# Re-timing of the per-batch slot schedule: projection, statistics and output jobs, with the DMA, Vector and GpSimd steps that follow them

A Trainium2 kernel in raw Bass, reviewed for correctness before it was run.

## The reference

~~~python
import numpy as np
import jax
import jax.numpy as jnp
def _softmax(x, axis=-1):
    return jax.nn.softmax(x, axis=axis)
def _gelu(x):
    return jax.nn.gelu(x, approximate=True)
def _silu(x):
    return jax.nn.silu(x)
def _sigmoid(x):
    return jax.nn.sigmoid(x)
def _layernorm(x, axis=-1, eps=1e-05):
    m = jnp.mean(x, axis=axis, keepdims=True)
    v = jnp.var(x, axis=axis, keepdims=True)
    return (x - m) / jnp.sqrt(v + eps)
def _scatter_add(tgt, idx, src, axis=0):
    return tgt.at[idx].add(src)
def _segment_sum(src, seg, n):
    return jax.ops.segment_sum(src, seg, n)
kernel_name = 'mk_conv_seq_d1_conv_nchw512_r2_6f6ea7'
def setup_inputs(seed: int=0):
    np.random.seed(seed)
    _w = jnp.asarray
    def _rec_inputs():
        import jax
        import jax.numpy as jnp
        _gk = jax.random.key(seed)
        x = 7.22e-05 + 1 * jax.random.normal(jax.random.fold_in(_gk, 1), (4, 256, 32, 32), jnp.float32)
        return x
    x = _rec_inputs()
    def _L0_conv_setup():
        import jax, jax.numpy as jnp
        import numpy as np
        N_HEADS = 4
        N_GROUPS = 32
        EPS = 1e-05
        def _group_norm(x, w, b):
            bsz, c, h, wd = x.shape
            xg = x.reshape(bsz, N_GROUPS, c // N_GROUPS, h, wd)
            mean = xg.mean(axis=(2, 3, 4), keepdims=True)
            var = xg.var(axis=(2, 3, 4), keepdims=True)
            xg = (xg - mean) * jax.lax.rsqrt(var + EPS)
            x = xg.reshape(bsz, c, h, wd)
            return x * w[None, :, None, None] + b[None, :, None, None]
        def _conv1x1(x, w, b):
            return jnp.einsum('bchw,oc->bohw', x, w) + b[None, :, None, None]
        key = jax.random.key(seed)
        ks = jax.random.split(key, 6)
        c = 256
        x = jax.random.normal(ks[0], (4, c, 32, 32), dtype=jnp.float32)
        s = 1.0 / np.sqrt(c)
        wq = jax.random.normal(ks[1], (c, c), dtype=jnp.float32) * s
        wk = jax.random.normal(ks[2], (c, c), dtype=jnp.float32) * s
        wv = jax.random.normal(ks[3], (c, c), dtype=jnp.float32) * s
        wp = jax.random.normal(ks[4], (c, c), dtype=jnp.float32) * s
        zeros = jnp.zeros((c,), dtype=jnp.float32)
        return {'x': x, 'gn_w': jnp.ones((c,), dtype=jnp.float32), 'gn_b': zeros, 'wq': wq, 'bq': zeros, 'wk': wk, 'bk': zeros, 'wv': wv, 'bv': zeros, 'wp': wp, 'bp': zeros}
    _L0_conv_all = _L0_conv_setup()
    _L0_conv_in = {k: v for k, v in _L0_conv_all.items() if k in ('gn_w', 'gn_b', 'wq', 'bq', 'wk', 'bk', 'wv', 'bv', 'wp', 'bp')}
    del _L0_conv_all
    return {'x': x, 'L0_conv_gn_w': _L0_conv_in['gn_w'], 'L0_conv_gn_b': _L0_conv_in['gn_b'], 'L0_conv_wq': _L0_conv_in['wq'], 'L0_conv_bq': _L0_conv_in['bq'], 'L0_conv_wk': _L0_conv_in['wk'], 'L0_conv_bk': _L0_conv_in['bk'], 'L0_conv_wv': _L0_conv_in['wv'], 'L0_conv_bv': _L0_conv_in['bv'], 'L0_conv_wp': _L0_conv_in['wp'], 'L0_conv_bp': _L0_conv_in['bp']}
def reference(x, L0_conv_gn_w, L0_conv_gn_b, L0_conv_wq, L0_conv_bq, L0_conv_wk, L0_conv_bk, L0_conv_wv, L0_conv_bv, L0_conv_wp, L0_conv_bp):
    import jax
    import jax.numpy as jnp
    def _L0_conv_ref(x, gn_w, gn_b, wq, bq, wk, bk, wv, bv, wp, bp):
        import jax, jax.numpy as jnp
        import numpy as np
        N_HEADS = 4
        N_GROUPS = 32
        EPS = 1e-05
        def _group_norm(x, w, b):
            bsz, c, h, wd = x.shape
            xg = x.reshape(bsz, N_GROUPS, c // N_GROUPS, h, wd)
            mean = xg.mean(axis=(2, 3, 4), keepdims=True)
            var = xg.var(axis=(2, 3, 4), keepdims=True)
            xg = (xg - mean) * jax.lax.rsqrt(var + EPS)
            x = xg.reshape(bsz, c, h, wd)
            return x * w[None, :, None, None] + b[None, :, None, None]
        def _conv1x1(x, w, b):
            return jnp.einsum('bchw,oc->bohw', x, w) + b[None, :, None, None]
        bsz, c, h, wd = x.shape
        hd = c // N_HEADS
        hw = h * wd
        x_n = _group_norm(x, gn_w, gn_b)
        q = _conv1x1(x_n, wq, bq)
        k = _conv1x1(x_n, wk, bk)
        v = _conv1x1(x_n, wv, bv)
        def to_heads(t):
            return t.reshape(bsz, N_HEADS, hd, hw).transpose(0, 1, 3, 2)
        q, k, v = (to_heads(q), to_heads(k), to_heads(v))
        scale = hd ** (-0.5)
        attn = jnp.einsum('bhqd,bhkd->bhqk', q, k) * scale
        attn = jax.nn.softmax(attn, axis=-1)
        out = jnp.einsum('bhqk,bhkd->bhqd', attn, v)
        out = out.transpose(0, 1, 3, 2).reshape(bsz, c, h, wd)
        out = _conv1x1(out, wp, bp)
        return x + out
    def _gn(v, G=32, eps=1e-05):
        B_, C_, H_, W_ = v.shape
        g = v.reshape(B_, G, C_ // G, H_, W_)
        m = jnp.mean(g, axis=(2, 3, 4), keepdims=True)
        s = jnp.var(g, axis=(2, 3, 4), keepdims=True)
        return ((g - m) / jnp.sqrt(s + eps)).reshape(v.shape)
    def _ln_c(v, eps=1e-06):
        m = jnp.mean(v, axis=1, keepdims=True)
        s = jnp.var(v, axis=1, keepdims=True)
        return (v - m) / jnp.sqrt(s + eps)
    def _ln_t(v, eps=1e-05):
        m = jnp.mean(v, axis=-1, keepdims=True)
        s = jnp.var(v, axis=-1, keepdims=True)
        return (v - m) / jnp.sqrt(s + eps)
    def _to_tokens(v):
        B_, C_, H_, W_ = v.shape
        return v.reshape(B_, C_, H_ * W_).transpose(0, 2, 1)
    def _from_tokens(t, like):
        B_, C_, H_, W_ = like.shape
        return t.transpose(0, 2, 1).reshape(B_, C_, H_, W_)
    x = _L0_conv_ref(x, L0_conv_gn_w, L0_conv_gn_b, L0_conv_wq, L0_conv_bq, L0_conv_wk, L0_conv_bk, L0_conv_wv, L0_conv_bv, L0_conv_wp, L0_conv_bp)
    return x
_drawn_inputs = setup_inputs
def setup_inputs(seed=0):
    import zlib
    import numpy as np
    out = dict(_drawn_inputs(seed))
    spreads = {'L0_conv_gn_w': (1.0, 0.2),
     'L0_conv_gn_b': (0.0, 0.1),
     'L0_conv_bq': (0.0, 0.8),
     'L0_conv_bk': (0.0, 0.8),
     'L0_conv_bv': (0.0, 0.1),
     'L0_conv_bp': (0.0, 0.1)}
    factors = {}
    for name, (base, spread) in spreads.items():
        noise = np.random.default_rng([zlib.crc32(name.encode()), seed]).standard_normal(out[name].shape)
        drawn = base * np.exp(spread * noise) if base else spread * noise
        out[name] = jnp.asarray(drawn.astype(out[name].dtype))
    for name, factor in factors.items():
        out[name] = (out[name] * factor).astype(out[name].dtype)
    return out
~~~

## The kernel before

This version passed the check below.

~~~python
from contextlib import ExitStack
import concourse.bass as bass
from concourse import mybir
F32 = mybir.dt.float32
F16 = mybir.dt.float16
ALU = mybir.AluOpType
ACT = mybir.ActivationFunctionType
AX = mybir.AxisListType
def attention_block(nc, x, gn_w, gn_b, wq, bq, wk, bk, wv, bv, wp, bp, out):
    B, C, IH, IW = x.shape
    HW = IH * IW
    P = 128
    HEADS = 4
    D = C // HEADS
    GROUP = C // 32
    CT = C // P
    NK = HW // P
    HALF = HW // 2
    QT = HALF // P
    UNITS = HEADS * 2
    SPU = 4
    CPS = NK // SPU
    SLOTS = UNITS * SPU
    TOTAL = B * SLOTS
    LAG = 4
    TAIL = LAG + 9
    MX_AHEAD = 6
    MXJ = 2 * QT + 1
    PR = 8
    PV = D + 1
    EPS = 1e-5
    Z_SCALE = 512.0
    W_SCALE = 1024.0
    QKV_SCALE = 32.0
    M_SCALE = QKV_SCALE * QKV_SCALE
    O_SCALE = 128.0
    P_LOG = 8.317766166719343
    SM_SCALE = D ** -0.5
    x_v = x.rearrange("b (t p) h w -> b p t (h w)", p=P)
    out_v = out.rearrange("b (t p) h w -> b p t (h w)", p=P)
    JOBS = {0: ("k", 1, 1, 0), 1: ("y", 0, 0, -1), 2: ("q", 1, 1, 0), 3: ("v", 1, 0, 0), 4: ("mean", 0, 0, 1),
            5: ("o", 1, 1, -1), 6: ("var", 0, 0, 1), 8: ("y", 1, 0, -1), 9: ("y", 0, 1, -1), 10: ("y", 1, 1, -1),
            11: ("v", 1, 1, 0), 13: ("o", 0, 0, 0), 15: ("k", 0, 0, 1), 16: ("k", 0, 1, 1), 18: ("q", 0, 0, 1),
            20: ("q", 0, 1, 1), 22: ("v", 0, 0, 1), 23: ("o", 0, 1, 0), 24: ("v", 0, 1, 1), 26: ("k", 1, 0, 1),
            28: ("q", 1, 0, 1), 29: ("o", 1, 0, 0)}
    TAIL_JOBS = {0: ("y", 0, 0, -1), 3: ("y", 1, 0, -1), 5: ("o", 1, 1, -1), 7: ("y", 0, 1, -1), 8: ("y", 1, 1, -1)}
    FIRST_JOBS = [("k", 0, 0), ("k", 0, 1), ("q", 0, 0), ("q", 0, 1), ("k", 1, 0), ("q", 1, 0),
                  ("v", 0, 0), ("v", 0, 1)]
    LONG = ("k", "q", "v", "y")
    ctx = ExitStack()
    with ctx:
        def sb(name, shape, dt=F32):
            return ctx.enter_context(nc.sbuf_tensor(name, shape, dt))
        def sem(name):
            return ctx.enter_context(nc.semaphore(name))
        ident = sb("ident", [P, P])
        group_avg = sb("group_avg", [P, P])
        w_in = {n: sb(f"w_in_{n}", [P, CT, C]) for n in "kqvp"}
        wT = {n: sb(f"wT_{n}", [P, CT, C]) for n in "kqvp"}
        w_sc = {n: sb(f"w_sc_{n}", [P, CT, C]) for n in "kqvp"}
        w_hi = {n: sb(f"w_hi_{n}", [P, CT, C], F16) for n in "kqvp"}
        w_lo = {n: sb(f"w_lo_{n}", [P, CT, C], F16) for n in "kqvp"}
        vec_rows = sb("vec_rows", [6 * CT, P])
        vec_cols = sb("vec_cols", [P, 6 * CT])
        vec = {n: vec_cols[:, CT * m:CT * (m + 1)] for m, n in enumerate(("gn_w", "gn_b", "k", "q", "v", "p"))}
        gam_sc = sb("gam_sc", [P, CT])
        w_gnb = sb("w_gnb", [P, 3, CT])
        bias = {n: sb(f"bias_{n}", [P, CT]) for n in "kqvp"}
        bias_s = {n: sb(f"bias_s_{n}", [P, CT]) for n in "kq"}
        wp_bv = sb("wp_bv", [P, CT])
        xin = sb("xin", [P, CT, HW])
        bn = sb("bn", [P, CT, 2, 6])
        mv = sb("mv", [P, CT, 2])
        gmean = sb("gmean", [P, CT])
        dev = sb("dev", [P, CT])
        dev2 = sb("dev2", [P, CT])
        gvar = sb("gvar", [P, CT])
        veps = sb("veps", [P, CT])
        expo = sb("expo", [P, CT])
        eps = sb("eps", [P, CT])
        first_use = sb("first_use", [P, CT])
        rstd = sb("rstd", [P, CT])
        z_a = sb("z_a", [P, CT])
        z_hi = sb("z_hi", [P, CT, HW], F16)
        z_lo = sb("z_lo", [P, CT, HW], F16)
        e32 = {n: sb(f"e32_{n}", [P, 2, HALF]) for n in "kq"}
        kq_hi = {n: sb(f"st_hi_{n}", [P, HW], F16) for n in "kq"}
        kq_lo = {n: sb(f"st_lo_{n}", [P, HW], F16) for n in "kq"}
        k_both = sb("k_both", [P, HEADS, HW], F16)
        q_twice = sb("q_twice", [P, HEADS, HW], F16)
        k_one = sb("k_one", [D + 1, HEADS, HW], F16)
        q_max = sb("q_max", [D + 1, HEADS, HW], F16)
        v_hi = sb("v_hi", [P, CT, NK, 2, PV], F16)
        v_lo = sb("v_lo", [P, CT, NK, 2, D], F16)
        mx8 = sb("mx8", [P, 2, QT, 2])
        mx4 = sb("mx4", [P, 2, QT])
        shift_row = sb("shift_row", [QT, 2, P], F16)
        p32 = sb("p32", [P, SPU, CPS * HALF])
        p_hi = sb("p_hi", [P, PR, CPS, HALF], F16)
        p_lo = sb("p_lo", [P, PR, CPS, HALF], F16)
        rden = sb("rden", [P, 2, QT])
        o32 = sb("o32", [P, 2, QT, P])
        oT_hi = sb("oT_hi", [P, CT, HW], F16)
        oT_lo = sb("oT_lo", [P, CT, HW], F16)
        y32 = sb("y32", [P, CT, HW])
        xres = sb("xres", [P, CT, HW])
        def pb(name, n=1):
            return ctx.enter_context(nc.psum_tensor(name, [P, 512 * n], F32))
        st = [pb("st0", 2), pb("st1", 2)]
        mxb = [pb("mx0"), pb("mx1")]
        pv = pb("pv")
        gen = pb("gen")
        weight_banks = [st[0][:, 0:512], st[0][:, 512:1024], st[1][:, 0:512], mxb[0]]
        first_banks = [st[0][:, 0:512], st[0][:, 512:1024], st[1][:, 0:512], st[1][:, 512:1024],
                       st[0][:, 0:512], st[0][:, 512:1024], st[1][:, 0:512], st[1][:, 512:1024]]
        pv_v = pv[:, 0:QT * PV].rearrange("p (t n) -> p t n", n=PV)
        s_w = {n: sem(f"s_w_{n}") for n in "kqvp"}
        s_vec = sem("s_vec")
        s_xin = [sem(f"s_xin{t}") for t in range(CT)]
        s_xres = sem("s_xres")
        s_const = sem("s_const")
        s_cfill = sem("s_cfill")
        s_vecT = sem("s_vecT")
        s_cols = sem("s_cols")
        s_wT = sem("s_wT")
        s_gam = sem("s_gam")
        s_wraw = sem("s_wraw")
        s_wsc = sem("s_wsc")
        s_whi = sem("s_whi")
        s_wlo = sem("s_wlo")
        s_gnb = sem("s_gnb")
        s_gnb_v = sem("s_gnb_v")
        s_bias = sem("s_bias")
        s_wpbv = sem("s_wpbv")
        s_mv = sem("s_mv")
        s_gmean = sem("s_gmean")
        s_dev = sem("s_dev")
        s_gvar = sem("s_gvar")
        s_za = sem("s_za")
        s_z32 = sem("s_z32")
        s_zhi = sem("s_zhi")
        s_zlo = [sem(f"s_zlo{t}") for t in range(CT)]
        s_gen_full = sem("s_gen_full")
        s_e32 = {n: sem(f"s_e32_{n}") for n in "kq"}
        s_hi = {n: sem(f"s_hi_{n}") for n in "kqvo"}
        s_lo = {n: sem(f"s_lo_{n}") for n in "kqvo"}
        s_dup = {n: sem(f"s_dup_{n}") for n in "kq"}
        s_first = {n: [sem(f"s_first_{n}{h}") for h in range(2)] for n in "kq"}
        s_first_low = {n: sem(f"s_first_low_{n}") for n in "kq"}
        s_mx_full = sem("s_mx_full")
        s_mx_free = sem("s_mx_free")
        s_shift = sem("s_shift")
        s_shift_dma = sem("s_shift_dma")
        s_st = sem("s_st")
        s_exp = sem("s_exp")
        s_phi = sem("s_phi")
        s_plo_dve = sem("s_plo_dve")
        s_plo_pool = sem("s_plo_pool")
        s_pv = sem("s_pv")
        s_o32 = sem("s_o32")
        s_y = sem("s_y")
        s_yx = sem("s_yx")
        s_out = sem("s_out")
        s_ones = sem("s_ones")
        block = ctx.enter_context(nc.Block())
        def wait(eng, s, v):
            if v > 0:
                eng.wait_ge(s, v)
        def place(G):
            return divmod(G, SLOTS)
        def job_at(G):
            b, g = place(G)
            table = JOBS if b < B else TAIL_JOBS
            if G < 0 or g not in table:
                return None
            kind, i, j, rel = table[g]
            return (kind, i, j, b + rel) if 0 <= b + rel < B else None
        def tail_bank(G):
            return st[0][:, 0:512] if G == TOTAL + max(TAIL_JOBS) else gen
        def nth(i, j, b):
            return 4 * b + 2 * i + j
        def slot_of(G):
            return G if 0 <= G < TOTAL else None
        def maxima_at(G):
            U, n = divmod(G + MX_AHEAD, SPU)
            return (U, 2 * n) if U < B * UNITS else None
        def shift_at(G):
            return (G + 2) // SPU if G % SPU == 2 and (G + 2) // SPU < B * UNITS else None
        def long_at(G):
            todo = job_at(G)
            return todo is not None and todo[0] in LONG
        def unit(U):
            b, u = divmod(U, UNITS)
            return b, 2 * (u // 4) + u % 2, (u // 2) % 2
        def lo_on_dve(G):
            return G % SPU == 1
        def dve_lows(G):
            return sum(lo_on_dve(n) for n in range(G + 1))
        def wait_p_lo(eng, G):
            if lo_on_dve(G):
                wait(eng, s_plo_dve, dve_lows(G))
            else:
                wait(eng, s_plo_pool, G + 1 - dve_lows(G))
        def halves(j):
            return slice(j * HALF, (j + 1) * HALF)
        def v_rows(tile, i, j):
            return tile[:, i, 4 * j:4 * j + 4, :, 0:D].rearrange("p c h d -> p (c h) d")
        def p_of(tile, G):
            return tile[:, G % SPU, :].rearrange("p (c n) -> p c n", n=HALF)
        @block.sync
        def _(sp):
            for t in range(CT):
                sp.dma_start(xin[:, t, :], x_v[0, :, t, :]).then_inc(s_xin[t], 16)
            for n, w in (("v", wv), ("p", wp)):
                sp.dma_start(w_in[n][:, :, :], w.rearrange("(t p) c -> p t c", p=P)).then_inc(s_w[n], 16)
            def load_next(b, t):
                wait(sp, s_zlo[t], b)
                sp.dma_start(xin[:, t, :], x_v[b, :, t, :]).then_inc(s_xin[t], 16)
            def dup(n, p, b, h, signal):
                wait(sp, (s_lo if n == "k" else s_hi)[n], nth(p, 1, b) + 1)
                top, second = (k_both, kq_lo[n]) if n == "k" else (q_twice, kq_hi[n])
                rows = slice(h * D, (h + 1) * D)
                sp.dma_start(top[0:D, 2 * p + h, :], kq_hi[n][rows, :]).then_inc(signal, 16)
                sp.dma_start(top[D:P, 2 * p + h, :], second[rows, :]).then_inc(signal, 16)
            def dup_low(n, p, b, signal):
                wait(sp, s_lo[n], nth(p, 1, b) + 1)
                dst, src = (k_one, kq_hi[n]) if n == "k" else (q_max, kq_lo[n])
                for h in range(2):
                    sp.dma_start(dst[0:D, 2 * p + h, :], src[h * D:(h + 1) * D, :]).then_inc(signal, 16)
            def dup_all(n, p, b):
                for h in range(2):
                    dup(n, p, b, h, s_dup[n])
                dup_low(n, p, b, s_dup[n])
            def shift_to_row(U):
                _, head, half = unit(U)
                wait(sp, s_mx_free, MXJ * (U + 1))
                sp.dma_start(q_max[D:D + 1, head, halves(half)], shift_row[:, U % 2, :]).then_inc(s_shift_dma, 16)
            def store(b):
                for m in range(4):
                    i, j = m % 2, m // 2
                    wait(sp, s_yx, 4 * b + m + 1)
                    sp.dma_start(out_v[b, :, i, halves(j)], y32[:, i, halves(j)]).then_inc(s_out, 16)
            def slot(G):
                b, g = place(G)
                U = shift_at(G)
                if U is not None:
                    shift_to_row(U)
                if g == 2 and b < B:
                    dup_all("k", 1, b)
                if g == 4 and b < B:
                    dup_all("q", 1, b)
                if g == 12 and b > 0:
                    store(b - 1)
                if g in (15, 19) and b + 2 < B:
                    load_next(b + 2, (g - 15) // 4)
                if g == 23 and b < B:
                    wait(sp, s_yx, 4 * b)
                    sp.dma_start(xres[:, :, :], x_v[b]).then_inc(s_xres, 16)
                if g == 19 and b + 1 < B:
                    dup_all("k", 0, b + 1)
                if g == 22 and b + 1 < B:
                    dup_all("q", 0, b + 1)
            for n in "kq":
                for h in range(2):
                    dup(n, 0, 0, h, s_first[n][h])
            for n in "kq":
                dup_low(n, 0, 0, s_first_low[n])
            for t in range(CT):
                load_next(1, t)
            for n in "kq":
                for signal in (*s_first[n], s_first_low[n]):
                    sp.wait_ge(signal, 16 * 2)
                sp.sem_inc(s_dup[n], 16 * 6)
            shift_to_row(0)
            for G in range(TOTAL + TAIL):
                slot(G)
            sp.wait_ge(s_out, 16 * 4 * B)
        @block.tensor
        def _(pe):
            held = []
            def bank_empty():
                if not held:
                    return
                kind, i, j, b = held.pop()
                if kind in "kq":
                    wait(pe, s_e32[kind], nth(i, j, b) + 1)
                elif kind in "vo":
                    wait(pe, s_lo[kind], nth(i, j, b) + 1)
                elif kind == "y":
                    wait(pe, s_y, 4 * b + i + 2 * j + 1)
                else:
                    wait(pe, {"mean": s_gmean, "var": s_gvar, "gnb": s_gnb, "gnb_v": s_gnb_v, "wpbv": s_wpbv}[kind], b + 1)
            def parts(dst, lhs, rhs, first=True):
                for t in range(CT):
                    (lh, ll), (rh, rl) = lhs(t), rhs(t)
                    for n, (a, c) in enumerate(((lh, rh), (lh, rl), (ll, rh))):
                        yield nc.tensor.matmul(dst, a, c, start=first and t == 0 and n == 0,
                                               stop=t == CT - 1 and n == 2, skip_group_check=True)
            def job(kind, i, j, b, bank=gen):
                if kind in "kqv":
                    for t in range(CT):
                        wait(pe, s_zlo[t], b + 1)
                if kind == "mean":
                    wait(pe, s_mv, b + 1)
                if kind == "var":
                    wait(pe, s_dev, b + 1)
                if kind == "o":
                    wait(pe, s_o32, UNITS * b + 4 * i + 2 * j + 2)
                if kind == "y":
                    wait(pe, s_lo["o"], nth(1, j, b) + 1)
                if bank is gen:
                    bank_empty()
                half = halves(j)
                o = slice(i * P, (i + 1) * P)
                if kind in "kq":
                    for mm in parts(bank[:, :], lambda t: (w_hi[kind][:, t, o], w_lo[kind][:, t, o]),
                                    lambda t: (z_hi[:, t, half], z_lo[:, t, half])):
                        last = mm
                if kind == "v":
                    for c in range(4):
                        k = slice((4 * j + c) * P, (4 * j + c + 1) * P)
                        for mm in parts(bank[:, c * P:(c + 1) * P], lambda t: (z_hi[:, t, k], z_lo[:, t, k]),
                                        lambda t: (w_hi["v"][:, t, o], w_lo["v"][:, t, o]), first=c == 0):
                            last = mm
                if kind == "y":
                    for mm in parts(bank[:, :], lambda t: (w_hi["p"][:, t, o], w_lo["p"][:, t, o]),
                                    lambda t: (oT_hi[:, t, half], oT_lo[:, t, half])):
                        last = mm
                if kind == "o":
                    for q in range(QT):
                        last = nc.tensor.transpose(bank[:, q * P:(q + 1) * P], o32[:, j, q, :], ident[:, :])
                if kind == "mean":
                    last = nc.tensor.matmul(bank[:, 0:CT], group_avg[:, :], mv[:, :, 0], start=True, stop=True)
                if kind == "var":
                    last = nc.tensor.matmul(bank[:, 0:CT], group_avg[:, :], dev2[:, :], start=True, stop=True)
                last.then_inc(s_gen_full, 1)
                if bank is gen:
                    held.append((kind, i, j, b))
            def maximum(U, j):
                _, head, half = unit(U)
                wait(pe, s_mx_free, MXJ * U + j - 1)
                q = half * HALF + (j // 2) * P
                nc.tensor.matmul(mxb[(MXJ * U + j) % 2][:, :], q_twice[:, head, q:q + P],
                                 k_both[:, head, (j % 2) * 512:(j % 2 + 1) * 512],
                                 start=True, stop=True).then_inc(s_mx_full, 1)
            def shift_transpose(U):
                n = MXJ * U + MXJ - 1
                wait(pe, s_mx_free, n - 1)
                wait(pe, s_shift, U + 1)
                nc.tensor.transpose(mxb[n % 2][0:QT, 0:P], mx4[:, U % 2, :], ident[:, :]).then_inc(s_mx_full, 1)
            def scores(G):
                U, s = divmod(G, SPU)
                _, head, half = unit(U)
                q = halves(half)
                if s == 0:
                    wait(pe, s_shift_dma, 16 * (U + 1))
                wait(pe, s_exp, G - 1)
                for c in range(CPS):
                    k = slice((CPS * s + c) * P, (CPS * s + c + 1) * P)
                    dst = st[G % 2][:, c * HALF:(c + 1) * HALF]
                    nc.tensor.matmul(dst, k_both[:, head, k], q_twice[:, head, q], start=True, stop=False)
                    last = nc.tensor.matmul(dst, k_one[:, head, k], q_max[:, head, q], start=False, stop=True)
                last.then_inc(s_st, 1)
            def weigh(G):
                U, s = divmod(G, SPU)
                b, head, _ = unit(U)
                wait(pe, s_phi, G + 1)
                wait_p_lo(pe, G)
                if s == 0:
                    wait(pe, s_o32, U)
                    if U % 4 == 0:
                        wait(pe, s_lo["v"], U // 2 + 2)
                for c in range(CPS):
                    k = CPS * s + c
                    vh, vl = v_hi[:, head // 2, k, head % 2, :], v_lo[:, head // 2, k, head % 2, :]
                    for q in range(QT):
                        qs = slice(q * P, (q + 1) * P)
                        hi, lo = p_hi[:, G % PR, c, qs], p_lo[:, G % PR, c, qs]
                        nc.tensor.matmul(pv_v[:, q, :], hi, vh, start=k == 0 and q == 0,
                                         stop=False, skip_group_check=True)
                        nc.tensor.matmul(pv_v[:, q, 0:D], hi, vl, start=False, stop=False, skip_group_check=True)
                        last = nc.tensor.matmul(pv_v[:, q, :], lo, vh, start=False,
                                                stop=k == NK - 1, skip_group_check=True)
                last.then_inc(s_pv, 1)
            def slot(G):
                if G < TOTAL:
                    scores(G)
                done, top, todo, old = shift_at(G), maxima_at(G), job_at(G), slot_of(G - LAG)
                early = done is not None and long_at(G)
                if early:
                    job(*todo)
                if done is not None:
                    shift_transpose(done)
                if top:
                    U, n = top
                    if n == 0 and U % 4 == 0:
                        for kind in "kq":
                            wait(pe, s_dup[kind], 16 * 6 * (U // 4 + 1))
                    maximum(U, n)
                if todo and not early:
                    job(*todo, tail_bank(G))
                if early and old is not None:
                    weigh(old)
                if top:
                    maximum(U, n + 1)
                if old is not None and not early:
                    weigh(old)
            def transpose_weights(m, n):
                pe.wait_ge(s_w[n], 16)
                for t in range(CT):
                    for o in range(CT):
                        last = nc.tensor.transpose(weight_banks[m][:, t * C + o * P:t * C + (o + 1) * P],
                                                   w_in[n][:, o, t * P:(t + 1) * P], ident[:, :])
                last.then_inc(s_wT, 1)
            def times_column(matrices, signal):
                bank_empty()
                for m, (n, column) in enumerate(matrices):
                    for o in range(CT):
                        for t in range(CT):
                            last = nc.tensor.matmul(gen[:, m * CT + o:m * CT + o + 1],
                                                    wT[n][:, t, o * P:(o + 1) * P], column[:, t:t + 1],
                                                    start=m == o == t == 0, stop=t == CT - 1, skip_group_check=True)
                last.then_inc(s_gen_full, 1)
                held.append((signal, 0, 0, 0))
            pe.wait_ge(s_const, 2)
            pe.wait_ge(s_vec, 16 * 6)
            nc.tensor.transpose(pv[:, 0:6 * CT], vec_rows[:, :], ident[0:6 * CT, 0:6 * CT]).then_inc(s_vecT, 1)
            job("mean", 0, 0, 0)
            transpose_weights(0, "k")
            job("var", 0, 0, 0)
            transpose_weights(1, "q")
            transpose_weights(2, "v")
            pe.wait_ge(s_wraw, 2)
            pe.wait_ge(s_cols, 1)
            times_column([("k", vec["gn_b"]), ("q", vec["gn_b"])], "gnb")
            transpose_weights(3, "p")
            for n, ((kind, i, j), bank) in enumerate(zip(FIRST_JOBS, first_banks)):
                pe.wait_ge(s_wlo, {"k": 1, "q": 2, "v": 3}[kind])
                if n < 3:
                    pe.wait_ge(s_wraw, max(n + 1, 2))
                    pe.wait_ge(s_wsc, (n + 1) * CT)
                if n >= 4:
                    pe.wait_ge(s_e32["k" if n < 6 else "q"], n % 2 + 1)
                job(kind, i, j, 0, bank)
            times_column([("v", vec["gn_b"])], "gnb_v")
            for n in "kq":
                pe.wait_ge(s_first[n][0], 16 * 2)
            pe.wait_ge(s_wraw, 4)
            pe.wait_ge(s_wsc, 4 * CT)
            for j in range(MXJ - 1):
                maximum(0, j)
            pe.wait_ge(s_bias, 3)
            times_column([("p", bias["v"])], "wpbv")
            shift_transpose(0)
            for n in "kq":
                pe.wait_ge(s_first[n][1], 16 * 2)
            for j in range(4):
                maximum(1, j)
            pe.wait_ge(s_e32["k"], 3)
            pe.wait_ge(s_e32["q"], 3)
            pe.wait_ge(s_lo["v"], 2)
            for n in "kq":
                pe.wait_ge(s_first_low[n], 16 * 2)
            pe.wait_ge(s_ones, 2)
            for G in range(TOTAL + TAIL):
                slot(G)
        @block.scalar
        def _(act):
            filled = [0]
            for m, a in enumerate((gn_w, gn_b, bk, bq, bv, bp)):
                act.dma_start(vec_rows[CT * m:CT * (m + 1), :], a.rearrange("(t p) -> t p", p=P)).then_inc(s_vec, 16)
            for n, w in (("k", wk), ("q", wq)):
                act.dma_start(w_in[n][:, :, :], w.rearrange("(t p) c -> p t c", p=P)).then_inc(s_w[n], 16)
            act.wait_ge(s_const, 2)
            nc.scalar.activation(first_use[:, :], eps[:, :], ACT.Exp)
            def bank_full():
                filled[0] += 1
                act.wait_ge(s_gen_full, filled[0])
            def job(kind, i, j, b, bank=gen):
                bank_full()
                if kind in "kq":
                    wait(act, s_lo[kind], nth(i, j, b) - 1)
                    nc.scalar.activation(e32[kind][:, j, :], bank[:, :], ACT.Identity, bias=bias_s[kind][:, i:i + 1],
                                         scale=QKV_SCALE / (Z_SCALE * W_SCALE)).then_inc(s_e32[kind], 1)
                if kind == "v":
                    nc.scalar.activation(v_rows(v_hi, i, j), bank[:, :].rearrange("p (n d) -> p n d", d=D), ACT.Copy,
                                         scale=QKV_SCALE / (Z_SCALE * W_SCALE)).then_inc(s_hi["v"], 1)
                if kind == "o":
                    nc.scalar.activation(oT_hi[:, i, halves(j)], bank[:, :], ACT.Copy, scale=O_SCALE)\
                      .then_inc(s_hi["o"], 1)
                if kind == "y":
                    act.wait_ge(s_bias, 4)
                    wait(act, s_out, 64 * b)
                    nc.scalar.activation(y32[:, i, halves(j)], bank[:, :], ACT.Identity,
                                         bias=bias["p"][:, i:i + 1], scale=1.0 / (O_SCALE * W_SCALE)).then_inc(s_y, 1)
                if kind == "mean":
                    nc.scalar.activation(gmean[:, :], bank[:, 0:CT], ACT.Copy).then_inc(s_gmean, 1)
                if kind == "var":
                    nc.scalar.activation(gvar[:, :], bank[:, 0:CT], ACT.Copy).then_inc(s_gvar, 1)
            def exponent(G):
                wait(act, s_st, G + 1)
                if G >= SPU:
                    wait_p_lo(act, G - SPU)
                nc.scalar.activation(p32[:, G % SPU, :], st[G % 2][:, :], ACT.Exp, scale=SM_SCALE / M_SCALE)\
                  .then_inc(s_exp, 1)
            def p_high(G):
                wait(act, s_exp, G + 1)
                wait(act, s_pv, G + 1 - PR)
                nc.scalar.activation(p_hi[:, G % PR, :, :], p_of(p32, G), ACT.Copy).then_inc(s_phi, 1)
            def slot(G):
                b, g = place(G)
                if G < TOTAL:
                    exponent(G)
                if slot_of(G - 1) is not None:
                    p_high(G - 1)
                todo = job_at(G)
                if todo:
                    job(*todo, tail_bank(G))
                if g in (11, 12) and b + 1 < B:
                    z_high(b + 1, g - 11)
            def z_high(b, t):
                wait(act, s_z32, CT * b + t + 1)
                nc.scalar.activation(z_hi[:, t, :], xin[:, t, :], ACT.Copy).then_inc(s_zhi, 1)
            def from_bank(dst, signal):
                bank_full()
                nc.scalar.activation(dst, gen[:, 0:dst.free_size()], ACT.Copy).then_inc(signal, 1)
            def raw_weights(m, n):
                act.wait_ge(s_wT, m + 1)
                nc.scalar.activation(wT[n][:, :, :], weight_banks[m][:, :].rearrange("p (t o) -> p t o", t=CT),
                                     ACT.Copy).then_inc(s_wraw, 1)
            def split_weights(m, n):
                for t in range(CT):
                    scale = W_SCALE if n == "p" else gam_sc[:, t:t + 1]
                    nc.scalar.activation(w_sc[n][:, t, :], weight_banks[m][:, t * C:(t + 1) * C], ACT.Copy,
                                         scale=scale).then_inc(s_wsc, 1)
                act.wait_ge(s_wsc, CT * (m + 1))
                nc.scalar.activation(w_hi[n][:, :, :], w_sc[n][:, :, :], ACT.Copy).then_inc(s_whi, 1)
            job("mean", 0, 0, 0)
            raw_weights(0, "k")
            job("var", 0, 0, 0)
            raw_weights(1, "q")
            act.wait_ge(s_gam, 1)
            split_weights(0, "k")
            z_high(0, 0)
            z_high(0, 1)
            from_bank(w_gnb[:, 0:2, :].rearrange("p n o -> p (n o)"), s_gnb)
            split_weights(1, "q")
            raw_weights(2, "v")
            split_weights(2, "v")
            raw_weights(3, "p")
            act.wait_ge(s_bias, 2)
            for (kind, i, j), bank in zip(FIRST_JOBS, first_banks):
                job(kind, i, j, 0, bank)
            from_bank(w_gnb[:, 2, :], s_gnb_v)
            split_weights(3, "p")
            from_bank(wp_bv[:, :], s_wpbv)
            for G in range(TOTAL + TAIL):
                slot(G)
        @block.vector
        def _(dve):
            def then(ins):
                dve.drain()
            def row_max(U, j):
                wait(dve, s_mx_full, MXJ * U + j + 1)
                nc.vector.reduce_max(mx8[:, U % 2, j // 2, j % 2:j % 2 + 1], mxb[(MXJ * U + j) % 2][:, :], AX.X)\
                  .then_inc(s_mx_free, 1)
            def join_max(U):
                wait(dve, s_mx_free, MXJ * U + 2 * QT)
                nc.vector.tensor_tensor(mx4[:, U % 2, :], mx8[:, U % 2, :, 0], mx8[:, U % 2, :, 1], ALU.max)\
                  .then_inc(s_shift, 1)
            def row_out(U):
                n = MXJ * U + MXJ - 1
                wait(dve, s_mx_full, n + 1)
                wait(dve, s_shift_dma, 16 * (U - 1))
                nc.vector.tensor_scalar(shift_row[:, U % 2, :], mxb[n % 2][0:QT, 0:P], -1.0 / M_SCALE,
                                        P_LOG / SM_SCALE, ALU.mult, ALU.add).then_inc(s_mx_free, 1)
            def low(kind, i, j, b):
                wait(dve, s_hi[kind], nth(i, j, b) + 1)
                if kind in "kq":
                    half = halves(j)
                    nc.vector.tensor_tensor(kq_lo[kind][:, half], e32[kind][:, j, :], kq_hi[kind][:, half],
                                            ALU.subtract).then_inc(s_lo[kind], 1)
                    return
                if kind == "v":
                    hi, lo, scale = v_rows(v_hi, i, j), v_rows(v_lo, i, j), QKV_SCALE / (Z_SCALE * W_SCALE)
                    full = low_bank[0][:, :].rearrange("p (n d) -> p n d", d=D)
                else:
                    hi, lo, scale = oT_hi[:, i, halves(j)], oT_lo[:, i, halves(j)], O_SCALE
                    full = low_bank[0][:, :]
                nc.vector.scalar_tensor_tensor(out=lo, in0=full, scalar=scale, in1=hi, op0=ALU.mult,
                                               op1=ALU.subtract).then_inc(s_lo[kind], 1)
            low_bank = [gen]
            def p_low(G):
                wait(dve, s_phi, G + 1)
                nc.vector.tensor_tensor(p_lo[:, G % PR, :, :], p_of(p32, G), p_hi[:, G % PR, :, :], ALU.subtract)\
                  .then_inc(s_plo_dve, 1)
            def normalise(U):
                _, head, half = unit(U)
                wait(dve, s_pv, SPU * (U + 1))
                then(nc.vector.reciprocal(rden[:, U % 2, :], pv_v[:, :, D]))
                nc.vector.tensor_tensor(o32[:, half, :, (U % 2) * D:(U % 2 + 1) * D], pv_v[:, :, 0:D],
                                        rden[:, U % 2, :].unsqueeze(2).to_broadcast([P, QT, D]), ALU.mult)\
                  .then_inc(s_o32, 1)
            def channel_stats(b, t):
                wait(dve, s_xin[t], 16 * (b + 1))
                for n in range(2):
                    then(nc.vector.bn_stats(bn[:, t, n, :], xin[:, t, n * 512:(n + 1) * 512]))
                ins = nc.vector.bn_aggr(mv[:, t, :], bn[:, t, :, :].rearrange("p n s -> p (n s)"))
                if t == CT - 1:
                    ins.then_inc(s_mv, 1)
            def about_group_mean(b):
                wait(dve, s_gmean, b + 1)
                wait(dve, s_mv, b + 1)
                then(nc.vector.tensor_tensor(dev[:, :], mv[:, :, 0], gmean[:, :], ALU.subtract))
                then(nc.vector.tensor_tensor(dev[:, :], dev[:, :], dev[:, :], ALU.mult))
                nc.vector.tensor_tensor(dev2[:, :], dev[:, :], mv[:, :, 1], ALU.add).then_inc(s_dev, 1)
            def z_of(b, t):
                wait(dve, s_za, b + 1)
                nc.vector.tensor_scalar(xin[:, t, :], xin[:, t, :], gmean[:, t:t + 1], z_a[:, t:t + 1],
                                        ALU.subtract, ALU.mult).then_inc(s_z32, 1)
            def z_low(b):
                wait(dve, s_zhi, CT * (b + 1))
                nc.vector.tensor_tensor(z_lo[:, CT - 1, :], xin[:, CT - 1, :], z_hi[:, CT - 1, :], ALU.subtract)\
                  .then_inc(s_zlo[CT - 1], 1)
            def residual(i, j, b):
                wait(dve, s_y, 4 * b + i + 2 * j + 1)
                wait(dve, s_xres, 16 * (b + 1))
                nc.vector.tensor_tensor(y32[:, i, halves(j)], y32[:, i, halves(j)], xres[:, i, halves(j)], ALU.add)\
                  .then_inc(s_yx, 1)
            def slot(G):
                b, g = place(G)
                s = G % SPU
                old = slot_of(G - LAG - 1)
                if old is not None and old % SPU == SPU - 1:
                    normalise(old // SPU)
                done, top = shift_at(G), maxima_at(G)
                early = done is not None and long_at(G)
                U, n = top or (None, None)
                todo = job_at(G - 1)
                if early and todo and todo[0] in "kqvo":
                    low(*todo)
                if done is not None:
                    row_out(done)
                if top:
                    row_max(U, n)
                if not early and todo and todo[0] in "kqvo":
                    low(*todo)
                if todo and todo[0] == "y" and G > TOTAL:
                    residual(*todo[1:])
                if top:
                    row_max(U, n + 1)
                if slot_of(G - 2) is not None and lo_on_dve(G - 2):
                    p_low(G - 2)
                if top and n == 2 * QT - 2:
                    join_max(U)
                if b + 1 < B:
                    if g in (0, 2):
                        channel_stats(b + 1, g // 2)
                    if g == 5:
                        about_group_mean(b + 1)
                    if g in (8, 9):
                        z_of(b + 1, g - 8)
                    if g == 13:
                        z_low(b + 1)
            nc.vector.memset(v_hi[:, :, :, :, D], QKV_SCALE).then_inc(s_ones, 1)
            for t in range(CT):
                channel_stats(0, t)
            dve.wait_ge(s_vecT, 1)
            nc.vector.tensor_copy(vec_cols[:, :], pv[:, 0:6 * CT]).then_inc(s_cols, 1)
            dve.wait_ge(s_cols, 1)
            nc.vector.tensor_scalar(gam_sc[:, :], vec["gn_w"], W_SCALE, None, ALU.mult).then_inc(s_gam, 1)
            about_group_mean(0)
            for t in range(CT):
                z_of(0, t)
            z_low(0)
            dve.wait_ge(s_gnb, 1)
            for m, n in enumerate("kq"):
                then(nc.vector.tensor_tensor(bias[n][:, :], w_gnb[:, m, :], vec[n], ALU.add))
                nc.vector.tensor_scalar(bias_s[n][:, :], bias[n][:, :], QKV_SCALE, None, ALU.mult)\
                  .then_inc(s_bias, 1)
            for kind, i, j in FIRST_JOBS[:4]:
                low(kind, i, j, 0)
            dve.wait_ge(s_gnb_v, 1)
            nc.vector.tensor_tensor(bias["v"][:, :], w_gnb[:, 2, :], vec["v"], ALU.add).then_inc(s_bias, 1)
            for j in range(MXJ - 1):
                row_max(0, j)
            join_max(0)
            row_out(0)
            for j in range(4):
                row_max(1, j)
            for (kind, i, j), bank in zip(FIRST_JOBS[4:], first_banks[4:]):
                low_bank[0] = bank
                low(kind, i, j, 0)
            low_bank[0] = gen
            dve.wait_ge(s_wpbv, 1)
            nc.vector.tensor_tensor(bias["p"][:, :], wp_bv[:, :], vec["p"], ALU.add).then_inc(s_bias, 1)
            for G in range(TOTAL + TAIL):
                slot(G)
        @block.gpsimd
        def _(pool):
            def then(ins):
                pool.drain()
            def norm_factors(b):
                wait(pool, s_gvar, b + 1)
                then(nc.gpsimd.tensor_tensor(veps[:, :], gvar[:, :], eps[:, :], ALU.add))
                then(nc.gpsimd.tensor_tensor(rstd[:, :], veps[:, :], expo[:, :], ALU.pow))
                then(nc.gpsimd.tensor_tensor(z_a[:, :], rstd[:, :], rstd[:, :], ALU.mult))
                then(nc.gpsimd.tensor_tensor(z_a[:, :], z_a[:, :], veps[:, :], ALU.mult))
                then(nc.gpsimd.tensor_scalar(z_a[:, :], z_a[:, :], -0.5 * Z_SCALE, 1.5 * Z_SCALE, ALU.mult, ALU.add))
                nc.gpsimd.tensor_tensor(z_a[:, :], z_a[:, :], rstd[:, :], ALU.mult).then_inc(s_za, 1)
            def z_low(b):
                wait(pool, s_zhi, CT * b + 1)
                nc.gpsimd.tensor_tensor(z_lo[:, 0, :], xin[:, 0, :], z_hi[:, 0, :], ALU.subtract).then_inc(s_zlo[0], 1)
            def high(kind, i, j, b):
                wait(pool, s_e32[kind], nth(i, j, b) + 1)
                wait(pool, s_dup[kind], 16 * 6 * (2 * b + i))
                nc.gpsimd.tensor_copy(kq_hi[kind][:, halves(j)], e32[kind][:, j, :]).then_inc(s_hi[kind], 1)
            def residual(i, j, b):
                wait(pool, s_y, 4 * b + i + 2 * j + 1)
                wait(pool, s_xres, 16 * (b + 1))
                nc.gpsimd.tensor_tensor(y32[:, i, halves(j)], y32[:, i, halves(j)], xres[:, i, halves(j)], ALU.add)\
                  .then_inc(s_yx, 1)
            def p_low(G):
                wait(pool, s_phi, G + 1)
                nc.gpsimd.tensor_tensor(p_lo[:, G % PR, :, :], p_of(p32, G), p_hi[:, G % PR, :, :], ALU.subtract)\
                  .then_inc(s_plo_pool, 1)
            def slot(G):
                b, g = place(G)
                todo = job_at(G - 1)
                if todo and todo[0] in "kq":
                    high(*todo)
                if slot_of(G - 2) is not None and not lo_on_dve(G - 2):
                    p_low(G - 2)
                if todo and todo[0] == "y" and G <= TOTAL:
                    residual(*todo[1:])
                if b + 1 < B:
                    if g == 7:
                        norm_factors(b + 1)
                    if g == 12:
                        z_low(b + 1)
            nc.gpsimd.memset(ident[:, :], 0.0).then_inc(s_cfill, 1)
            nc.gpsimd.memset(group_avg[:, :], 1.0 / GROUP).then_inc(s_cfill, 1)
            nc.gpsimd.memset(expo[:, :], -0.5).then_inc(s_cfill, 1)
            nc.gpsimd.memset(eps[:, :], EPS).then_inc(s_cfill, 1)
            pool.wait_ge(s_cfill, 4)
            nc.gpsimd.affine_select(out=ident[:, :], in_=ident[:, :], compare_op=ALU.not_equal, fill=1.0, base=0,
                                    pattern=[[-1, P]], channel_multiplier=1).then_inc(s_const, 1)
            blocks = group_avg[:, :].rearrange("p (g n) -> p g n", n=GROUP)
            then(nc.gpsimd.affine_select(out=blocks, in_=blocks, compare_op=ALU.is_ge, fill=0.0, base=0,
                                         pattern=[[-GROUP, P // GROUP], [0, GROUP]], channel_multiplier=1))
            nc.gpsimd.affine_select(out=blocks, in_=blocks, compare_op=ALU.is_ge, fill=0.0, base=GROUP - 1,
                                    pattern=[[GROUP, P // GROUP], [0, GROUP]], channel_multiplier=-1)\
              .then_inc(s_const, 1)
            pool.drain()
            nc.gpsimd.memset(k_one[D:D + 1, :, :], M_SCALE).then_inc(s_ones, 1)
            pool.drain()
            def low_weights(m, n):
                pool.wait_ge(s_whi, m + 1)
                nc.gpsimd.tensor_tensor(w_lo[n][:, :, :], w_sc[n][:, :, :], w_hi[n][:, :, :], ALU.subtract)\
                  .then_inc(s_wlo, 1)
            norm_factors(0)
            low_weights(0, "k")
            z_low(0)
            low_weights(1, "q")
            low_weights(2, "v")
            for kind, i, j in FIRST_JOBS[:6]:
                high(kind, i, j, 0)
            low_weights(3, "p")
            for G in range(TOTAL + TAIL):
                slot(G)
_INS = ["x", "L0_conv_gn_w", "L0_conv_gn_b", "L0_conv_wq", "L0_conv_bq", "L0_conv_wk", "L0_conv_bk",
        "L0_conv_wv", "L0_conv_bv", "L0_conv_wp", "L0_conv_bp"]
def kernel(**inputs):
    import numpy as _np
    import concourse.bacc as _bacc
    from concourse import mybir as _mybir
    from concourse.bass_utils import run_bass_kernel_spmd as _run
    nc = _bacc.Bacc("TRN2", target_bir_lowering=False, num_devices=1)
    arrays, args = {}, []
    for name in _INS:
        a = _np.ascontiguousarray(inputs[name])
        arrays[f"in_{name}_dram"] = a
        args.append(nc.dram_tensor(f"in_{name}_dram", a.shape, _mybir.dt.from_np(a.dtype), kind="ExternalInput").ap())
    shape = inputs["x"].shape
    args.append(nc.dram_tensor("out_0_dram", shape, _mybir.dt.float32, kind="ExternalOutput").ap())
    attention_block(nc, *args)
    r = _run(nc, [arrays], core_ids=[0])
    return r.results[0]["out_0_dram"]
~~~

## The change

The kernel runs group norm, attention and the output projection as a software pipeline of 32 slots per batch, with side jobs placed in slots by the `JOBS` table. This version spreads those jobs more evenly. The previous batch's `y` projections move from slots 1 and 8 to 10 to slots 10, 11, 12 and 15, the `v` jobs finish earlier, and the next batch's `k`, `q` and `v` jobs are spaced out to slot 31. The SP, Vector and GpSimd steps that consume those results (stores, head duplication, group statistics, normalisation) move to later slots to match.

~~~diff
--- before.py
+++ after.py
@@ -37,13 +37,13 @@
     P_LOG = 8.317766166719343
     SM_SCALE = D ** -0.5
     x_v = x.rearrange("b (t p) h w -> b p t (h w)", p=P)
     out_v = out.rearrange("b (t p) h w -> b p t (h w)", p=P)
-    JOBS = {0: ("k", 1, 1, 0), 1: ("y", 0, 0, -1), 2: ("q", 1, 1, 0), 3: ("v", 1, 0, 0), 4: ("mean", 0, 0, 1),
-            5: ("o", 1, 1, -1), 6: ("var", 0, 0, 1), 8: ("y", 1, 0, -1), 9: ("y", 0, 1, -1), 10: ("y", 1, 1, -1),
-            11: ("v", 1, 1, 0), 13: ("o", 0, 0, 0), 15: ("k", 0, 0, 1), 16: ("k", 0, 1, 1), 18: ("q", 0, 0, 1),
-            20: ("q", 0, 1, 1), 22: ("v", 0, 0, 1), 23: ("o", 0, 1, 0), 24: ("v", 0, 1, 1), 26: ("k", 1, 0, 1),
-            28: ("q", 1, 0, 1), 29: ("o", 1, 0, 0)}
+    JOBS = {0: ("k", 1, 1, 0), 2: ("q", 1, 1, 0), 3: ("mean", 0, 0, 1), 4: ("v", 1, 0, 0), 6: ("o", 1, 1, -1),
+            7: ("var", 0, 0, 1), 8: ("v", 1, 1, 0), 10: ("y", 0, 0, -1), 11: ("y", 1, 0, -1),  12: ("y", 0, 1, -1),
+            13: ("o", 0, 0, 0), 15: ("y", 1, 1, -1), 16: ("k", 0, 0, 1), 18: ("k", 0, 1, 1), 20: ("q", 0, 0, 1),
+            21: ("o", 0, 1, 0), 23: ("q", 0, 1, 1), 24: ("v", 0, 0, 1), 26: ("v", 0, 1, 1),
+            28: ("k", 1, 0, 1), 29: ("o", 1, 0, 0), 31: ("q", 1, 0, 1)}
     TAIL_JOBS = {0: ("y", 0, 0, -1), 3: ("y", 1, 0, -1), 5: ("o", 1, 1, -1), 7: ("y", 0, 1, -1), 8: ("y", 1, 1, -1)}
     FIRST_JOBS = [("k", 0, 0), ("k", 0, 1), ("q", 0, 0), ("q", 0, 1), ("k", 1, 0), ("q", 1, 0),
                   ("v", 0, 0), ("v", 0, 1)]
     LONG = ("k", "q", "v", "y")
@@ -248,18 +248,18 @@
                 if g == 2 and b < B:
                     dup_all("k", 1, b)
                 if g == 4 and b < B:
                     dup_all("q", 1, b)
-                if g == 12 and b > 0:
+                if g == 17 and b > 0:
                     store(b - 1)
                 if g in (15, 19) and b + 2 < B:
                     load_next(b + 2, (g - 15) // 4)
                 if g == 23 and b < B:
                     wait(sp, s_yx, 4 * b)
                     sp.dma_start(xres[:, :, :], x_v[b]).then_inc(s_xres, 16)
-                if g == 19 and b + 1 < B:
+                if g == 20 and b + 1 < B:
                     dup_all("k", 0, b + 1)
-                if g == 22 and b + 1 < B:
+                if g == 25 and b + 1 < B:
                     dup_all("q", 0, b + 1)
             for n in "kq":
                 for h in range(2):
                     dup(n, 0, 0, h, s_first[n][h])
@@ -655,12 +655,12 @@
                     join_max(U)
                 if b + 1 < B:
                     if g in (0, 2):
                         channel_stats(b + 1, g // 2)
-                    if g == 5:
+                    if g == 6:
                         about_group_mean(b + 1)
-                    if g in (8, 9):
-                        z_of(b + 1, g - 8)
+                    if g in (9, 10):
+                        z_of(b + 1, g - 9)
                     if g == 13:
                         z_low(b + 1)
             nc.vector.memset(v_hi[:, :, :, :, D], QKV_SCALE).then_inc(s_ones, 1)
             for t in range(CT):
@@ -733,9 +733,9 @@
                     p_low(G - 2)
                 if todo and todo[0] == "y" and G <= TOTAL:
                     residual(*todo[1:])
                 if b + 1 < B:
-                    if g == 7:
+                    if g == 8:
                         norm_factors(b + 1)
                     if g == 12:
                         z_low(b + 1)
             nc.gpsimd.memset(ident[:, :], 0.0).then_inc(s_cfill, 1)
~~~

## The check

The check is the build for the chip, then a run in the instruction-level simulator with its race detector on. The run must end, and the outputs must be finite and agree with the reference within bounds. The ways it can end:

A. it passes
B. a data race: two accesses to the same memory (SBUF, PSUM or DRAM) that nothing orders, a PSUM bank conflict among them
C. a semaphore race: a wait that different increments can meet, or an increment or clear that is not ordered with a wait and can change what the wait sees
D. deadlock or hang: instructions wait on each other for ever, whether the build finds the cycle, the simulator stops, or the run times out
E. NaN or inf turns up in an output or on the way
F. wrong values: finite, but they differ from the reference by more than the check allows
G. a read of memory that was never written or still holds another tile's data, or an access out of bounds
H. the build refuses the kernel: no space, an operand or instruction that the hardware rules do not allow, or a check of the builder such as low-precision accumulation
I. the chip stops the program with an error

## The review, before the run

**Job order against counters.** Waits use `nth(i, j, b)` and `4 * b + i + 2 * j + 1`, so each kind must keep its order.
- `k` runs 16, 18, 28, then 0. `q` runs 20, 23, 31, then 2. `v` runs 24, 26, then 4, 8.
- `o` runs 13, 21, 29, then 6. `y` runs 10, 11, 12, 15 as (0,0), (1,0), (0,1), (1,1).
- All match their counters.

**gen bank.** Every job empties the previous holder first.
- Slots 2, 10, 18 and 26 are now the early ones, and slot 22 no longer is. PE and DVE both derive this from `long_at(G)`, so they agree.
- At 26, `v01` needs the low half of `v00`, which DVE does in slot 25. At 10, `y00` needs the low half of `v11` from slot 9. At 7, `var` needs `o11` from DVE slot 7, placed after the first `row_max`, as on PE. No cycle.

**Statistics chain.** `s_mv` comes at the end of DVE slot 2, mean on PE slot 3, `about_group_mean` at 6, var at 7, `norm_factors` at 8, `z_of` at 9 and 10, `z_high` at 11 and 12, and `z_low` at 12 and 13. Each producer precedes its consumer.

**z_hi and z_lo reuse.** The last reader for batch b is `v11` at slot 8. ACT takes that bank before `z_high` at 11, so the overwrite is ordered. `k00` at 16 waits on both `s_zlo`.

**v_hi and v_lo reuse.** `weigh` of batch b-1's last slot runs on PE slot 3, and `v10` now starts at 4. `v00` at 24 follows the last reader of heads 0 and 1 at PE slot 19. Safe.

**o32.** `o01` at 21 needs `s_o32` 8b+4, reached by DVE in slot 20. The next overwrite of that half is slot 32. `o11` at 6 needs the normalise of slot 4. Safe.

**k_both, q_twice, k_one, q_max.** Heads 0 and 1 are last read by scores in slot 15. The copies go out at SP 20 and 25, behind highs or lows that follow PE jobs 18 and 23. PE wants them at slot 26 through `wait(pe, s_dup[kind], 16 * 6 * (U // 4 + 1))`. This is tight, but not circular. Pool's `high` still waits on `s_dup`.

**y32 and xres.** ACT's `wait(act, s_out, 64 * b)` guards `y32`. `xres` for b loads at slot 23, after the Pool residual in slot 16. Stores in the middle batches at 17 follow that residual. Safe.

**The tail, which deserves the least trust.** The store moved to `if g == 17 and b > 0: store(b - 1)`. Its condition must hold once for each batch, B = 4 times in all.
- The SP loop is `for G in range(TOTAL + TAIL)`, with TOTAL = 4 * 32 = 128 and `TAIL = LAG + 9` = 13. So G ends at 140.
- `place(140)` is (4, 12), so in the tail g runs only from 0 to 12.
- With the old `g == 12`, the last trip, G = 140, called `store(3)`.
- With `g == 17`, the condition holds at G = 49, 81 and 113, which store batches 0, 1 and 2. Batch 3 would need G = 145, which the loop never reaches. Neither TAIL nor `TAIL_JOBS` changed, and no other line calls `store`.

Each store adds 4 * 16 = 64 to `s_out`, so three give 192. SP ends with `sp.wait_ge(s_out, 16 * 4 * B)`, which asks for 256. No other instruction increments `s_out`, so that wait never passes. The other engines finish: the tail's ACT `y` jobs need only 64 * 3 = 192, and DVE adds its residuals. SP then stands alone on its last instruction.

The last batch's output would also be unwritten, but the run does not end, so no comparison happens first. The other moved SP steps, at 20 and 25, are guarded by `b + 1 < B` and need no tail trip.

**Numerics, shapes and dtypes.** Nothing here changed.

Chances: A 2%, B 2%, C 1%, D 92%, E 1%, F 1%, G 1%, H 0%, I 0%.

Forecast: D.

## The result

The version deadlocked.

~~~text
DeadlockException: Deadlock detected!
simulate(): machine quiescent with 5 timeline(s) still parked — deadlock:
  core 0 I-8576: parked on SemWait { wait: SyncWait { sync_type: semaphore, id: 163, ant_name: Some("s_out"), wait_mode: sem_ge_imm, wait_value: Some(256), wait_reg: None }, receive_overhead_ns: 0 }
  core 0 I-8582: parked on SemWait { wait: SyncWait { sync_type: semaphore, id: 97, ant_name: Some("barrier_Pool_Activation_PE_DVE_SP_release"), wait_mode: sem_ge_imm, wait_value: Some(1), wait_reg: None }, receive_overhead_ns: 4 }
  core 0 I-8584: parked on SemWait { wait: SyncWait { sync_type: semaphore, id: 97, ant_name: Some("barrier_Pool_Activation_PE_DVE_SP_release"), wait_mode: sem_ge_imm, wait_value: Some(1), wait_reg: None }, receive_overhead_ns: 12 }
  core 0 I-8586: parked on SemWait { wait: SyncWait { sync_type: semaphore, id: 97, ant_name: Some("barrier_Pool_Activation_PE_DVE_SP_release"), wait_mode: sem_ge_imm, wait_value: Some(1), wait_reg: None }, receive_overhead_ns: 11 }
  core 0 I-8590: parked on SemWait { wait: SyncWait { sync_type: semaphore, id: 96, ant_name: Some("barrier_Pool_Activation_PE_DVE_SP_gather"), wait_mode: sem_ge_imm, wait_value: Some(4), wait_reg: None }, receive_overhead_ns: 8 }
  Core 0: SP is stuck at I-8576 (UnconditionalBranch, just after kernel.py:237): s_out (Sem163) is 192 and must be >= 256. Everything found on this core that adds to it has run; SP I-306 (DMACopy, kernel.py:242) is the last in program order.
  Core 0: DVE is stuck at I-8586 (EventSemaphore, just after kernel.py:628): barrier_Pool_Activation_PE_DVE_SP_release (Sem97) is 0 and must be >= 1. PL I-8591 (EventSemaphore) would add 4, but comes 1 instruction after I-8590, where PL is stuck.
  Core 0: PE is stuck at I-8584 (EventSemaphore, just after kernel.py:297): barrier_Pool_Activation_PE_DVE_SP_release (Sem97) is 0 and must be >= 1. PL I-8591 (EventSemaphore) would add 4, but comes 1 instruction after I-8590, where PL is stuck.
  Core 0: PL is stuck at I-8590 (EventSemaphore, just after kernel.py:725): barrier_Pool_Activation_PE_DVE_SP_gather (Sem96) is 3 and must be >= 4. SP I-8587 (Drain, just after kernel.py:237) would add 1, but comes 1 instruction after I-8576, where SP is stuck.
  Core 0: ACT is stuck at I-8582 (EventSemaphore, just after kernel.py:494): barrier_Pool_Activation_PE_DVE_SP_release (Sem97) is 0 and must be >= 1. PL I-8591 (EventSemaphore) would add 4, but comes 1 instruction after I-8590, where PL is stuck.
~~~

## The repair

A later version passed the same check. Against the failing version:

~~~diff
--- before.py
+++ after.py
@@ -38,12 +38,12 @@
     SM_SCALE = D ** -0.5
     x_v = x.rearrange("b (t p) h w -> b p t (h w)", p=P)
     out_v = out.rearrange("b (t p) h w -> b p t (h w)", p=P)
-    JOBS = {0: ("k", 1, 1, 0), 2: ("q", 1, 1, 0), 3: ("mean", 0, 0, 1), 4: ("v", 1, 0, 0), 6: ("o", 1, 1, -1),
-            7: ("var", 0, 0, 1), 8: ("v", 1, 1, 0), 10: ("y", 0, 0, -1), 11: ("y", 1, 0, -1),  12: ("y", 0, 1, -1),
-            13: ("o", 0, 0, 0), 15: ("y", 1, 1, -1), 16: ("k", 0, 0, 1), 18: ("k", 0, 1, 1), 20: ("q", 0, 0, 1),
-            21: ("o", 0, 1, 0), 23: ("q", 0, 1, 1), 24: ("v", 0, 0, 1), 26: ("v", 0, 1, 1),
-            28: ("k", 1, 0, 1), 29: ("o", 1, 0, 0), 31: ("q", 1, 0, 1)}
-    TAIL_JOBS = {0: ("y", 0, 0, -1), 3: ("y", 1, 0, -1), 5: ("o", 1, 1, -1), 7: ("y", 0, 1, -1), 8: ("y", 1, 1, -1)}
+    JOBS = {0: ("k", 1, 1, 0), 2: ("q", 1, 1, 0), 4: ("v", 1, 0, 0), 5: ("mean", 0, 0, 1), 6: ("o", 1, 1, -1),
+            8: ("v", 1, 1, 0), 9: ("var", 0, 0, 1), 10: ("y", 0, 0, -1), 12: ("y", 1, 0, -1), 13: ("o", 0, 0, 0),
+            14: ("y", 0, 1, -1), 16: ("k", 0, 0, 1), 17: ("y", 1, 1, -1), 18: ("k", 0, 1, 1), 20: ("q", 0, 0, 1),
+            21: ("o", 0, 1, 0), 23: ("q", 0, 1, 1), 24: ("v", 0, 0, 1), 26: ("v", 0, 1, 1), 28: ("k", 1, 0, 1),
+            29: ("o", 1, 0, 0), 30: ("q", 1, 0, 1)}
+    TAIL_JOBS = {0: ("y", 0, 0, -1), 2: ("y", 1, 0, -1), 4: ("o", 1, 1, -1), 5: ("y", 0, 1, -1), 6: ("y", 1, 1, -1)}
     FIRST_JOBS = [("k", 0, 0), ("k", 0, 1), ("q", 0, 0), ("q", 0, 1), ("k", 1, 0), ("q", 1, 0),
                   ("v", 0, 0), ("v", 0, 1)]
     LONG = ("k", "q", "v", "y")
@@ -235,10 +235,9 @@
                 _, head, half = unit(U)
                 wait(sp, s_mx_free, MXJ * (U + 1))
                 sp.dma_start(q_max[D:D + 1, head, halves(half)], shift_row[:, U % 2, :]).then_inc(s_shift_dma, 16)
-            def store(b):
-                for m in range(4):
-                    i, j = m % 2, m // 2
-                    wait(sp, s_yx, 4 * b + m + 1)
+            def store(b, j):
+                for i in range(CT):
+                    wait(sp, s_yx, 4 * b + 2 * j + i + 1)
                     sp.dma_start(out_v[b, :, i, halves(j)], y32[:, i, halves(j)]).then_inc(s_out, 16)
             def slot(G):
                 b, g = place(G)
@@ -249,10 +248,12 @@
                     dup_all("k", 1, b)
                 if g == 4 and b < B:
                     dup_all("q", 1, b)
-                if g == 17 and b > 0:
-                    store(b - 1)
-                if g in (15, 19) and b + 2 < B:
-                    load_next(b + 2, (g - 15) // 4)
+                if b > 0 and g == (14 if b < B else 3):
+                    store(b - 1, 0)
+                if b > 0 and g == (19 if b < B else 7):
+                    store(b - 1, 1)
+                if g in (16, 17) and b + 2 < B:
+                    load_next(b + 2, g - 16)
                 if g == 23 and b < B:
                     wait(sp, s_yx, 4 * b)
                     sp.dma_start(xres[:, :, :], x_v[b]).then_inc(s_xres, 16)
@@ -516,8 +517,8 @@
                 todo = job_at(G)
                 if todo:
                     job(*todo, tail_bank(G))
-                if g in (11, 12) and b + 1 < B:
-                    z_high(b + 1, g - 11)
+                if g in (12, 13) and b + 1 < B:
+                    z_high(b + 1, g - 12)
             def z_high(b, t):
                 wait(act, s_z32, CT * b + t + 1)
                 nc.scalar.activation(z_hi[:, t, :], xin[:, t, :], ACT.Copy).then_inc(s_zhi, 1)
@@ -658,9 +659,9 @@
                         channel_stats(b + 1, g // 2)
                     if g == 6:
                         about_group_mean(b + 1)
-                    if g in (9, 10):
-                        z_of(b + 1, g - 9)
-                    if g == 13:
+                    if g in (11, 12):
+                        z_of(b + 1, g - 11)
+                    if g == 14:
                         z_low(b + 1)
             nc.vector.memset(v_hi[:, :, :, :, D], QKV_SCALE).then_inc(s_ones, 1)
             for t in range(CT):
@@ -734,9 +735,9 @@
                 if todo and todo[0] == "y" and G <= TOTAL:
                     residual(*todo[1:])
                 if b + 1 < B:
-                    if g == 8:
+                    if g == 10:
                         norm_factors(b + 1)
-                    if g == 12:
+                    if g == 13:
                         z_low(b + 1)
             nc.gpsimd.memset(ident[:, :], 0.0).then_inc(s_cfill, 1)
             nc.gpsimd.memset(group_avg[:, :], 1.0 / GROUP).then_inc(s_cfill, 1)
~~~

## Which parts matter

Each of these was run through the same check:

- the repair without its part at lines 41 to 46 (from `JOBS = {0: ("k", 1, 1, 0), 2: ("q", 1, 1, 0), 3: ("mean", 0, 0, 1), 4:`) of the failing version: passed the check
- the repair without its part at lines 519 to 520 (from `if g in (11, 12) and b + 1 < B:`) of the failing version: passed the check
- the repair without its part at lines 661 to 663 (from `if g in (9, 10):`) of the failing version: passed the check
- the repair without its part at lines 737 to 739 (from `if g == 8:`) of the failing version: passed the check
- only the part of the repair at lines 41 to 46 (from `JOBS = {0: ("k", 1, 1, 0), 2: ("q", 1, 1, 0), 3: ("mean", 0, 0, 1), 4:`) of the failing version: deadlocked, as before
- only the part of the repair at lines 519 to 520 (from `if g in (11, 12) and b + 1 < B:`) of the failing version: deadlocked, as before

## Why

**The fault.** The change moved the call that writes out a finished batch from slot 12 to slot 17: `if g == 17 and b > 0:` followed by `store(b - 1)`. The SP loop that drives it, `for G in range(TOTAL + TAIL):`, kept its length.

SLOTS is 8 * 4 = 32 and B is 4, so TOTAL is 128. `TAIL = LAG + 9` is 13, so G runs from 0 to 140. `place(G)` is `divmod(G, SLOTS)`, so the tail is b = 4 with g from 0 to 12.

With the old `g == 12`, the calls came at G = 44, 76, 108 and 140. The last trip of the loop stored batch 3. With `g == 17`, they come at G = 49, 81 and 113. The fourth would need G = 145, which no trip reaches.

**The message.** Each `store` issues four DMAs of 16 increments on `s_out`, so three calls give 192. After the loop, SP executes `sp.wait_ge(s_out, 16 * 4 * B)`, which asks for 256.

The tool reports exactly this: `s_out (Sem163) is 192 and must be >= 256`. It adds that everything it found that adds to the semaphore has run. The last adder it names is the DMA at kernel.py:242, the line inside `store`. In code order the stores come first and the wait after them. No increment is left behind the wait, because the fourth store was never emitted.

The other four parked timelines follow from this one. PL waits at I-8590 for its gather semaphore to reach 4, and it is at 3. The missing increment is SP's I-8587, which comes after SP's stuck I-8576. ACT, PE and DVE wait for a release that PL's I-8591 would give, one instruction after PL's own wait. So four engines had reached the closing barrier and only SP had not.

**What the repair does.** It splits the store into `store(b, j)` and gives the tail its own slots: `g == (14 if b < B else 3)` and `g == (19 if b < B else 7)`. For b = 4 these are G = 131 and G = 135, both inside the loop.

There are then eight calls of two DMAs each: 8 * 2 * 16 = 256. This is a cure, because batch 3 is really written to `out`. Lowering the final wait to 192 would let SP pass it (not run) and leave that batch unwritten.

**What is unrelated.** The repair still passed without its new `JOBS` and `TAIL_JOBS`. It also passed without each of the shifts of `z_high`, of `z_of` with DVE's `z_low`, and of `norm_factors` with Pool's `z_low`. These four were left out one at a time. The tables alone, or the `z_high` shift alone, still deadlocked. The tail jobs therefore did not need moving: the failing version already computed the last `y` results, and only the store was missing.

**What is not settled.** The store edits alone were not run, nor the repair without them. `load_next` moved beside the store calls and was not tested by itself. By reading, it has no part in the `s_out` count. Leaving out several of the four parts together was not run either. A smaller repair would be `g == (17 if b < B else 12)` at the single call, which puts `store(3)` back at G = 140 (not run).

## On a chip

Yes. By the code, SP would wait for 256 on a semaphore that can only reach 192, so the kernel would never finish and the last batch's output would never be written. The Trainium skill's page "Debugging Trainium Hangs" lists an unsatisfiable semaphore wait among the causes of a hang, which ends when the execution timeout expires; no chip run is shown.

## The review in hindsight

The forecast was right, and so was the cause. The deciding step was to turn the loop bound into slot numbers: "`place(140)` is (4, 12), so in the tail g runs only from 0 to 12." From there it counted the trips on which `g == 17` holds, got 49, 81 and 113, and set 192 increments against the 256 that the final wait asks for. The tool printed the same two numbers.

It also checked that ACT's `wait(act, s_out, 64 * b)` needs only 192 in the tail. That is why it expected the other engines to finish and SP to stand alone, which agrees with the four engines parked at the closing barrier. The long passages on `gen`, `v_hi`, `o32` and the duplicated heads found those places safe. The runs agree as far as they go: with the rest of the repair in place, the failing version's job tables passed.

## What to carry to other kernels

When a step in a software pipeline moves to a later slot, recount the trips on which its condition holds, and include the shortened tail after the last full round. A slot number that occurs in every full round may not occur in the tail, so work out the last value of the loop variable before trusting the condition. Then compare the total increments with the kernel's final wait. If the total falls short because work was dropped, emit that work instead of lowering the wait.
